# A change to a kernel

A Trainium2 kernel in raw Bass. Each change is traced through the code before it is run; then its result is given, and at the end why.

## The inputs

The reference program's inputs, by name, type and shape:

~~~text
x: float32 [4, 512, 128]
ctx_1024: float32 [4, 77, 128]
L0_xattn_Wq: float32 [128, 128]
L0_xattn_bq: float32 [128]
L0_xattn_Wk: float32 [128, 128]
L0_xattn_bk: float32 [128]
L0_xattn_Wv: float32 [128, 128]
L0_xattn_bv: float32 [128]
L0_xattn_Wo: float32 [128, 128]
L0_xattn_bo: float32 [128]
L0_ffn_w_router: float32 [8, 128]
L0_ffn_Wg: float32 [8, 256, 128]
L0_ffn_Wu: float32 [8, 256, 128]
L0_ffn_Wd: float32 [8, 128, 256]
L0_ffn_sg: float32 [256, 128]
L0_ffn_su: float32 [256, 128]
L0_ffn_sd: float32 [128, 256]
L1_attn_W_qkv: float32 [384, 128]
L1_xattn_ln_media_w: float32 [128]
L1_xattn_ln_media_b: float32 [128]
L1_xattn_ln_lat_w: float32 [128]
L1_xattn_ln_lat_b: float32 [128]
L1_xattn_Wq: float32 [128, 1024]
L1_xattn_bq: float32 [1024]
L1_xattn_Wkv: float32 [128, 2048]
L1_xattn_bkv: float32 [2048]
L1_xattn_Wout: float32 [1024, 128]
L1_xattn_bout: float32 [128]
L1_ffn_cn_w1: float32 [128, 128]
L1_ffn_cn_b1: float32 [128]
L1_ffn_cn_w2: float32 [128, 64]
L1_ffn_cn_b2: float32 [64]
L1_ffn_cn_w3: float32 [64, 32]
L1_ffn_cn_b3: float32 [32]
L1_ffn_cn_w4: float32 [32, 1]
L1_ffn_cn_b4: float32 [1]
L1_ffn_gc_w1: float32 [128, 64]
L1_ffn_gc_b1: float32 [64]
L1_ffn_gc_w2: float32 [64, 32]
L1_ffn_gc_b2: float32 [32]
L1_ffn_gc_w3: float32 [32, 1]
L1_ffn_gc_b3: float32 [1]
L1_ffn_adaptive_range: float32 [1]
~~~

## The kernel

This version passes the check below. Parts that the changes do not touch are left out, as marked.

~~~python
from contextlib import ExitStack
import concourse.bass as bass
from concourse import mybir
F32 = mybir.dt.float32
F32R = mybir.dt.float32r
U32 = mybir.dt.uint32
ACT = mybir.ActivationFunctionType
ALU = mybir.AluOpType
AX = mybir.AxisListType
P = 128
B, S, D = 4, 512, 128
NT = S // P
TILES = B * NT
CK = 77
NH = 16
DH = D // NH
DW = 64
INNER = NH * DW
NHP = NH // 2
PAIRS = B * NHP
KEYS = S + CK
KEYS_PAD = KEYS + 1
KB = (KEYS + P - 1) // P
E, HID = 8, 256
EXPERTS = E + 1
HB = HID // P
CYCLES = 3
CHUNKS = (NH * CK + P - 1) // P
HG = 4
HPG = NH // HG
# ... lines 31 to 36 left out
SCALE_W = DW ** -0.5
# ... lines 38 to 42 left out
def chunk_rows(c):
    return min(P, NH * CK - P * c)
def chunk_heads(c):
    first = P * c // CK
    return first, (P * c + chunk_rows(c) - 1) // CK - first + 1
def value_pieces():
    pieces = []
    for h in range(NH):
        at = CK * h
        while at < CK * (h + 1):
            c = at // P
            end = min(CK * (h + 1), P * (c + 1))
            pieces += [(h, c, at - CK * h, at - P * c, end - at)]
            at = end
    return pieces
def between0(tt):
    b, t = divmod(tt, NT)
# ... lines 60 to 89 left out
        for kind, b in between0(tt):
# ... lines 91 to 106 left out
def lane_v_tasks():
# ... lines 108 to 111 left out
        for kind, b in between0(tt):
# ... lines 113 to 120 left out
    t += [("kv", 0), ("kv", 1)] + [("oD", 0, h) for h in range(2)]
# ... lines 122 to 125 left out
            t += [("twist", c, b)]
    t += [("back", b) for b in range(B - 2, B)]
    return {key: n for n, key in enumerate(t)}
# ... lines 129 to 134 stand in the diff
NORM_STEPS = {(p, slot): (i, b) for p, b in LAT_STEPS.items() for i, slot in enumerate((1, 3, 4, 6))}
def step_tasks(p):
    t = {}
    if p + 2 < PAIRS:
        t[0], t[3], t[5] = [("Q", p + 2)], [("K", p + 2)], [("Kt", p + 2)]
    if p + 1 < PAIRS:
        t[6] = [("c", p + 1)]
    b, hp = divmod(p, NHP)
    if b + 1 < B and hp >= NHP - KB:
        j = hp - (NHP - KB)
        t[2] = [("V", b + 1, 2 * j)]
        t[7] = [("V", b + 1, 2 * j + 1)]
    if b == 0 and hp < NHP - KB:
# ... lines 148 to 157 stand in the diff
    if p in LAT_STEPS:
        t.setdefault(9, []).append(("latT", LAT_STEPS[p]))
    return t
def splits(tasks, slot):
    now = [(key, 0) for key in tasks.get(slot, []) if key[0] in ("Q", "K", "Kt")]
    return ([(key, 1) for key in tasks.get(slot - 1, []) if key[0] in ("Q", "K")] + now
            + [(key, 1) for key, _ in now if key[0] == "Kt"])
# ... lines 165 to 171 stand in the diff
        for slot in range(SLOTS):
            t += step_tasks(p).get(slot, [])
    return {key: n for n, key in enumerate(t + EPILOGUE)}
PJ = proj_tasks()
def decoder(nc, x, ctx, wq0, bq0, wk0, bk0, wv0, bv0, wo0, bo0, w_router, w_g, w_u, w_d, s_g, s_u, s_d, w_qkv,
# ... lines 177 to 179 left out
    with es:
        def sb(name, shape, dt=F32):
            return es.enter_context(nc.sbuf_tensor(name, shape, dt))
        def sem(name):
            return es.enter_context(nc.semaphore(name))
# ... lines 185 to 189 left out
        XT = sb("XT", [P, B, S])
        Y = sb("Y", [P, B, NT, D])
        big_at = nc.sbuf_base
        BIG = sb("BIG", [P, 6656])
# ... lines 194 to 198 left out
        MEDT = sb("MEDT", [P, B, KEYS_PAD - S])
# ... lines 200 to 203 left out
        ident = sb("ident", [P, P])
# ... lines 205 to 207 left out
        hmask = sb("hmask", [P, NH])
        hmask_s = sb("hmask_s", [P, NH])
# ... lines 210 to 233 left out
        v0x = sb("v0x", [CK, B, NH, DH + 1])
        mx0 = sb("mx0", [P, 2, NH])
        r0 = sb("r0", [P, 2, NH])
# ... lines 237 to 251 left out
        KVB = sb("KVB", [P, B, D + NH])
        qa_at = (nc.sbuf_base + 31) // 32 * 32
        QA = [[sb(f"QA{r}{h}", [P, S], F32R) for h in range(2)] for r in range(3)]
        KA = [[sb(f"KA{r}{h}", [P, KEYS_PAD], F32R) for h in range(2)] for r in range(3)]
        QB = [[sb(f"QB{r}{h}", [P, S], F32R) for h in range(2)] for r in range(3)]
        KBt = [[sb(f"KB{r}{h}", [P, KEYS_PAD], F32R) for h in range(2)] for r in range(3)]
        mxm = sb("mxm", [P, 2, 2, NT])
# ... lines 259 to 269 stand in the diff
            return nc.alloc_sbuf_tensor_at(name, shape, F32R, offset=at)
        UPHI = over("UPHI", reg_at, [P, 2, EXPERTS * HB, P])
        UPLO = over("UPLO", vxa_at, [P, 2, EXPERTS * HB, P])
        XHI = over("XHI", reg_at + 4 * (6400 - 2 * S), [P, 2, S])
        XLO = over("XLO", xt_at, [P, B, S])
        WQHI, WQLO = over("WQHI", big_at + 4 * 5184, [P, INNER]), over("WQLO", wq1_at, [P, INNER])
        MEDHI, MEDLO = over("MEDHI", big_at + 4 * 6208, [P, B, KEYS_PAD - S]), over("MEDLO", medt_at, [P, B, KEYS_PAD - S])
        WKVHI, WKVLO = over("WKVHI", big_at + 4 * 3072, [P, 2 * INNER]), over("WKVLO", reg_at + 4 * (6400 - 2 * INNER), [P, 2 * INNER])
        LATHI, LATLO = over("LATHI", x_odd_at, [P, B, S]), over("LATLO", xt_at, [P, B, S])
        DG = Y[:].rearrange("p b t d -> p b (t d)")
        RBv = BIG[:, 0:2048].rearrange("p (b n) -> p b n", b=B)
        EX = BIG[:, 2048:6144].rearrange("p (r t n) -> p r t n", r=2, t=NT)
        GX = REG[:, 0:1024].rearrange("p (r n) -> p r n", r=2)
        SM = BIG[:, 0:2 * NH * CK].rearrange("p (r n) -> p r n", r=2)
        PT0 = BIG[:, 2560:2560 + 2 * CHUNKS * P].rearrange("p (r c n) -> p r c n", r=2, c=CHUNKS)
        QT0 = vflat[:, 3 * NW:3 * NW + 2048].rearrange("p (b n) -> p b n", b=B)
        ctxT = vflat[:, 3 * NW + 2048:3 * NW + 2048 + B * CK].rearrange("p (b k) -> p b k", b=B)
        ctxn = vflat[0:CK, 3 * NW + 2048 + 2 * B * CK:3 * NW + 2048 + 2 * B * CK + B * D].rearrange("p (b d) -> p b d", b=B)
        KBD = nc.alloc_sbuf_tensor_at("KBD", [P, B, HPG, CK], F32, offset=qa_at)
        VBD = nc.alloc_sbuf_tensor_at("VBD", [P, CHUNKS, B, 3 * (DH + 1)], F32, offset=qa_at + 4 * B * HPG * CK)
        bv1b = BIG[:, 5120:5120 + NHP * P].rearrange("p (c n) -> p c n", c=NHP)
        C0, C0T = Y, XT
        SG = BIG[:, 0:2048].rearrange("p (r n) -> p r n", r=4)
        HX = BIG[:, 2048:5120].rearrange("p (r k n) -> p r k n", r=3, k=HB)
        QD = X_EVEN[:].rearrange("p (b t) n -> p b t n", b=B)
        KD = Y
        VXv = vflat[:, 3 * NW:3 * NW + B * NT * (D + 1)].rearrange("p (b t n) -> p b t n", b=B, t=NT)
        SQ = vflat[:, 3 * NW + B * NT * (D + 1):3 * NW + B * NT * (D + 1) + 2 * NT * D].rearrange("p (a t n) -> p a t n", a=2, t=NT)
        NSQ = 2 * NT * NH
        sums_at = 3 * NW + B * NT * (D + 1) + 2 * NT * D
        SSQ = [vflat[:, sums_at + NSQ * b:sums_at + NSQ * b + NSQ] for b in range(B - 1)] + [BIG[:, 6520:6520 + NSQ]]
# ... lines 301 to 307 stand in the diff
        H1 = BIG[:, 0:2048].rearrange("p (b n) -> p b n", b=B)
        H2 = BIG[:, 2048:4096].rearrange("p (b n) -> p b n", b=B)
        H3 = BIG[:, 4096:6144].rearrange("p (b n) -> p b n", b=B)
        TH = REG[:, 0:2048].rearrange("p (b n) -> p b n", b=B)
        CP = REG[:, 2048:4096].rearrange("p (b n) -> p b n", b=B)
        PS = es.enter_context(nc.psum_tensor("PS", [P, 8, 512], F32))
        def bank_a(n):
            return PS[:, 4 + n % 2, :]
        def bank_v(n):
            return PS[:, 6 + n % 2, :]
        x_in = [sem(f"x_in{b}") for b in range(B)]
        ctx_in, w0_in, moe_in, qkv_in, perc_in, cn_in, wkv_in = (sem(n) for n in ("ctx_in", "w0_in", "moe_in", "qkv_in", "perc_in", "cn_in", "wkv_in"))
        consts = sem("consts")
        a_full, a_free, v_full, v_free = (sem(n) for n in ("a_full", "a_free", "v_full", "v_free"))
        var_ready, rstd_ready, x_ready = sem("var_ready"), sem("rstd_ready"), sem("x_ready")
        dve_seq, act_seq = sem("dve_seq"), sem("act_seq")
        sq_ready, ss_ready, rn_ready, diag_ready = (sem(n) for n in ("sq_ready", "ss_ready", "rn_ready", "diag_ready"))
        dots_ready, sim_ready, exp_ready = sem("dots_ready"), sem("sim_ready"), sem("exp_ready")
        xr_ready = sem("xr_ready")
        wide_hi, wide_lo, lathi_ready, latlo_ready, med_ready = (sem(n) for n in ("wide_hi", "wide_lo", "lathi_ready", "latlo_ready", "med_ready"))
        uphi_ready, uplo_ready, xhi_ready, xlo_ready = (sem(n) for n in ("uphi_ready", "uplo_ready", "xhi_ready", "xlo_ready"))
        vbd_in, bv1_ready, setup_done = (sem(n) for n in ("vbd_in", "bv1_ready", "setup_done"))
        s0_ready, s0_sub, p0_ready = (sem(n) for n in ("s0_ready", "s0_sub", "p0_ready"))
        dl_ready, etop_ready = sem("dl_ready"), sem("etop_ready")
        g_ready, u_ready, silu_ready, h_ready = (sem(n) for n in ("g_ready", "u_ready", "silu_ready", "h_ready"))
        vx_ones, sqq_ready, ssq_ready, lnorm_ready, pow_ready, qkn_ready, spe_ready, sp_ready, kvb_ready = (
            sem(n) for n in ("vx_ones", "sqq_ready", "ssq_ready", "lnorm_ready", "pow_ready", "qkn_ready", "spe_ready", "sp_ready", "kvb_ready"))
        pj_full, pj_free, hi_ready, twin_ready = (sem(n) for n in ("pj_full", "pj_free", "hi_ready", "twin_ready"))
# ... lines 336 to 341 stand in the diff
        WIDE = ([(wq1s[:, 512 * n:512 * n + 512], WQHI[:, 512 * n:512 * n + 512], WQLO[:, 512 * n:512 * n + 512]) for n in range(2)]
                + [(MEDT[:], MEDHI[:], MEDLO[:])]
                + [(wkv1s[:, 512 * n:512 * n + 512], WKVHI[:, 512 * n:512 * n + 512], WKVLO[:, 512 * n:512 * n + 512]) for n in range(4)])
# ... lines 345 to 353 stand in the diff
                sp.dma_start(XS["0"][:, NT * b:NT * b + NT, :], x[b].rearrange("(t p) d -> p t d", p=P)).then_inc(x_in[b], 16)
            sp.dma_start(ctx_sb[:], ctx.rearrange("b k d -> k b d")).then_inc(ctx_in, 16)
            for dst, src in ((wq0s, wq0), (wk0s, wk0), (wv0s, wv0), (wo0s, wo0)):
# ... lines 357 to 372 left out
            sp.dma_start(b1s[:, 1, :], bkv1[:, 0:NHP]).then_inc(perc_in, 16)
            sp.dma_start(b1s[:, 2, :], bkv1[:, NHP:2 * NHP]).then_inc(perc_in, 16)
# ... lines 375 to 387 left out
            sp.wait_ge(v_free, LV["v0",] + 1)
            for h, c, k0, r0, n in value_pieces():
                at = (DH + 1) * (h - chunk_heads(c)[0])
                sp.dma_start(VBD[r0:r0 + n, c, :, at:at + DH + 1], v0x[k0:k0 + n, :, h, :]).then_inc(vbd_in, 16)
            sp.wait_ge(u_ready, B * EXPERTS * HB)
            sp.dma_start(wkv1s, wkv1).then_inc(wkv_in, 16)
            for p in range(PAIRS):
                r = p % 3
                sp.wait_ge(pj_free, PJ["c", p] + 1)
# ... lines 397 to 405 left out
        def _(pool):
            pool.memset(ident[:], 0.0).then_inc(consts, 1)
# ... lines 408 to 421 left out
            pool.affine_select(out=hmask[:], in_=hmask[:], compare_op=ALU.is_ge, fill=0.0, base=0,
                               pattern=[[-DH, NH]], channel_multiplier=1).then_inc(consts, 1)
            pool.wait_ge(consts, 15)
            pool.affine_select(out=hmask[:], in_=hmask[:], compare_op=ALU.is_ge, fill=0.0, base=DH - 1,
                               pattern=[[DH, NH]], channel_multiplier=-1).then_inc(consts, 1)
# ... lines 427 to 431 left out
            def settled(ins):
                setup[0] += 1
                ins.then_inc(setup_done, 1)
                pool.wait_ge(setup_done, setup[0])
# ... lines 436 to 461 left out
            pool.wait_ge(v_free, LV["cb0",] + 1)
            def residual0(b):
                pool.wait_ge(a_full, LA["xT", "B", b] + 1)
                pool.tensor_tensor(xtile("A", b), xtile("A", b), CB0[:].unsqueeze(1).broadcast_to([P, NT, D]), ALU.add).then_inc(xr_ready, 1)
            for b in range(B - 1):
                residual0(b)
            def split_x(b):
                pool.wait_ge(xhi_ready, b + 1)
                pool.wait_ge(v_full, LV["router", b] + 1)
                pool.tensor_tensor(XLO[:, b, :], XT[:, b, :], XHI[:, b % 2, :].bitcast(F32), ALU.subtract).then_inc(xlo_ready, 1)
            def split_w(e):
                pool.wait_ge(uphi_ready, e + 1)
                blocks = slice(HB * e, HB * e + HB)
# ... lines 475 to 494 left out
            def invert(b):
                pool.wait_ge(ssq_ready, b + 1)
                pool.tensor_tensor(SSQ[b], SSQ[b], half_neg[:, 0:1].broadcast_to([P, NSQ]), ALU.pow).then_inc(pow_ready, 1)
# ... lines 498 to 508 left out
            split_wide(4)
            rstd(("D", 0))
            rstd(("lat", 0))
            split_lat(0)
# ... lines 513 to 519 stand in the diff
                for h in range(2):
                    own, other = slice(DW * h, DW * h + DW), slice(DW * (1 - h), DW * (1 - h) + DW)
                    pool.wait_ge(hi_ready, 6 * p + {"Q": 0, "K": 2, "Kt": 4}[kind] + h + 1)
                    if kind == "Q":
                        dst, src = QB[r][h][own, :], QA[r][h][own, :]
                    elif kind == "K":
                        dst, src = KA[r][h][other, 0:S], KA[r][h][own, 0:S]
                    else:
                        dst, src = KA[r][h][other, S:KEYS_PAD], KA[r][h][own, S:KEYS_PAD]
                    pool.tensor_copy(dst, src.bitcast(F32)).then_inc(twin_ready, 1)
                    pool.wait_ge(twin_ready, 6 * p + {"Q": 0, "K": 2, "Kt": 4}[kind] + h + 1)
            def residual1(b):
                pool.wait_ge(x_ready, LN["lat", b] + 1)
                pool.tensor_tensor(xtile("D", b), xtile("D", b), CB1[:].unsqueeze(1).broadcast_to([P, NT, D]), ALU.add).then_inc(xr_ready, 1)
                pool.wait_ge(xr_ready, B + b + 1)
            def rstd_alone(key):
                rstd(key)
                pool.wait_ge(rstd_ready, LN[key] + 1)
# ... lines 538 to 546 stand in the diff
                for slot in range(SLOTS):
                    for key in step_tasks(p).get(slot, []):
                        if key[0] in ("Q", "K", "Kt"):
                            twins(key)
                    if p in LAT_STEPS:
                        if slot == 1:
                            rstd_alone(("D", LAT_STEPS[p]))
                        elif slot == 4:
                            rstd_alone(("lat", LAT_STEPS[p]))
                        elif slot == 8:
# ... lines 557 to 560 left out
                    if p % NHP == 1 and p > 1 and slot == 7:
                        rstd_alone(("E", p // NHP - 1))
# ... lines 563 to 566 left out
        @block.scalar
        def _(act):
# ... lines 569 to 576 left out
            for b in range(B):
                act.wait_ge(x_in[b], 16)
                for t in range(NT):
                    tt = NT * b + t
                    act.activation(BIG[:, 2048 + 128 * tt:2048 + 128 * tt + 128], XS["0"][:, tt, :], ACT.Square,
# ... lines 582 to 596 left out
            def exp0(tt):
                act.wait_ge(s0_sub, tt + 1)
                act.activation(SM[:, tt % 2, :], SM[:, tt % 2, :], ACT.Exp, scale=SCALE_N).then_inc(p0_ready, 1)
            def exp_top(b):
                act.wait_ge(dl_ready, b + 1)
                act.activation(etop[:, b, :], dl[:, b, :], ACT.Exp).then_inc(etop_ready, 1)
# ... lines 603 to 615 left out
            for tt in range(TILES):
                if tt >= 2:
                    act.wait_ge(v_full, LV["pv0", tt - 2] + 1)
# ... lines 619 to 663 left out
            for n in range(B * EXPERTS * HB):
# ... lines 665 to 667 left out
                act.activation(SG[:, n % 4, :], PS[:, n % 2, :], ACT.Silu).then_inc(silu_ready, 1)
# ... lines 669 to 678 left out
                if n == HB * EXPERTS + 2:
                    act.wait_ge(v_full, LV["cb1",] + 1)
# ... lines 681 to 688 left out
            def soft_exp(b):
                act.wait_ge(qkn_ready, b + 1)
                act.activation(QD[:, b], QD[:, b], ACT.Exp).then_inc(spe_ready, 1)
                act.activation(KD[:, b], KD[:, b], ACT.Exp).then_inc(spe_ready, 1)
            def soft_ln(b):
                act.wait_ge(spe_ready, 2 * b + 2)
                act.activation(QD[:, b], QD[:, b], ACT.Ln, bias=ones[:, 0:1])
                act.activation(KD[:, b], KD[:, b], ACT.Ln, bias=ones[:, 0:1]).then_inc(sp_ready, 1)
            def latents(b):
# ... lines 698 to 703 stand in the diff
                soft_ln(b)
            last = B - 1
            evac(("qT", 0), QTD[:, 0, :])
            evac(("qT", 1), QTD[:, 1, :])
            act.wait_ge(v_full, LV["down", B - 1, E] + 1)
# ... lines 709 to 714 left out
            act.activation(SSQ[last], SSQ[last], ACT.Ln, scale=LN_SCALE).then_inc(act_seq, 1)
            act.wait_ge(act_seq, 1)
            act.activation(SSQ[last], SSQ[last], ACT.Exp, scale=-0.5, bias=lnb[:]).then_inc(lnorm_ready, 1)
# ... lines 718 to 720 left out
            def hi(key, h):
                kind, p = key
                r, hp = p % 3, p % NHP
                n = PJ[key]
                own = slice(DW * h, DW * h + DW)
                act.wait_ge(pj_full, n + 1)
                if p >= 3 and kind == "Q" and h == 0:
                    act.wait_ge(sw_ready, SLOTS * (p - 2))
                if kind == "Q":
                    dst, width, bias = QA[r][h][own, :], S, b1s[own, 0, hp:hp + 1]
                elif kind == "K":
                    dst, width, bias = KA[r][h][own, 0:S], S, b1s[own, 1, hp:hp + 1]
                else:
                    dst, width, bias = KA[r][h][own, S:KEYS_PAD], KEYS_PAD - S, b1s[own, 1, hp:hp + 1]
                act.activation(dst, PS[own, 6 + n % 2, 0:width], ACT.Identity, bias=bias).then_inc(hi_ready, 1)
# ... lines 736 to 741 stand in the diff
                        hi(key, h)
                elif key[0] == "soft":
                    for b in range(2, B):
# ... lines 745 to 747 left out
                elif key[0] == "qT":
                    evac(key, QTD[:, key[1], :])
            for p in range(STEPS):
                tasks = step_tasks(p)
                for slot in range(SLOTS):
                    g = SLOTS * p + slot
                    j = slot % KB
                    rows = min(P, KEYS - P * j)
                    act.wait_ge(sw_ready, g + 1)
                    if g >= 4:
                        act.wait_ge(pv_ready, g - 3)
# ... lines 759 to 766 stand in the diff
            act.wait_ge(cn_in, N_CN)
            global_layers = ((gact1[:], 64, ACT.Gelu, 1.0 / S, gnb[0:64, 0:1]), (gact2[:], 32, ACT.Gelu, 1.0, gnb[0:32, 1:2]),
                             (gth[:], P, ACT.Tanh, 0.5, cbias[:, 1:2]))
            layers = ((H1, ACT.Gelu, 1.0, cnb[:, 0:1]), (H2, ACT.Gelu, 1.0, cnb[:, 1:2]),
                      (H3, ACT.Gelu, 1.0, cnb[:, 2:3]), (TH, ACT.Tanh, 0.5, cbias[:, 0:1]))
            for c, group, layer in [(c, group, layer) for c in range(CYCLES) for group in coupling_groups(c) for layer in range(4)]:
                dst, func, scale, bias = layers[layer]
                for b in group:
# ... lines 775 to 778 left out
                    evac(("cn", c, layer, b), dst[:, b, :], func=func, scale=scale, bias=bias)
                if c == 0 and layer < 3:
                    if layer == 2:
                        act.wait_ge(coef_ready, 1)
                    gdst, rows, func, scale, bias = global_layers[layer]
                    evac(("gn", layer), gdst, rows=rows, cols=B, func=func, scale=scale, bias=bias)
        @block.vector
        def _(dve):
            count = [0]
            def link(ins):
                count[0] += 1
                ins.then_inc(dve_seq, 1)
                dve.wait_ge(dve_seq, count[0])
            def norm_stats(key, src, rows=P):
# ... lines 793 to 795 left out
                link(ins)
                for t in range(NT):
                    ins = dve.bn_aggr(out=mv[0:rows, n, t, :], in_=st[0:rows, n % 2, t, :])
                link(ins)
                dve.tensor_scalar_add(ve[0:rows, n, :], mv[0:rows, n, :, 1], LN_EPS).then_inc(var_ready, 1)
            def norm_apply(key, src, dst, rows=P):
                n = LN[key]
                dve.wait_ge(rstd_ready, n + 1)
                for t in range(NT):
                    ins = dve.tensor_scalar(dst[0:rows, t, :], src[0:rows, t, :], mv[0:rows, n, t, 0:1], rs[0:rows, n, t:t + 1],
                                            ALU.subtract, ALU.mult)
# ... lines 807 to 815 left out
            for b in range(B):
                dve.wait_ge(rn_ready, b + 1)
                dve.tensor_tensor(DG[:, b, :].rearrange("p (t n) -> p t n", t=NT), ident[:].unsqueeze(1).broadcast_to([P, NT, P]),
                                  rn[:, NT * b:NT * b + NT].unsqueeze(2).broadcast_to([P, NT, P]), ALU.mult).then_inc(diag_ready, 1)
            def sims(b):
                for j in range(NT):
# ... lines 822 to 826 left out
                    if b >= 2:
                        dve.wait_ge(v_full, LV["oA", b - 2] + 1)
                    dve.tensor_tensor(EX[:, b % 2, j, :], PS[:, j, :], GX[:, n % 2, :], ALU.mult).then_inc(sim_ready, 1)
            def out_a(b):
# ... lines 831 to 834 left out
                dve.wait_ge(v_full, n + 1)
# ... lines 836 to 842 left out
            def context0():
                n = LV["k0",]
                dve.wait_ge(v_full, n + 1)
# ... lines 846 to 851 left out
                dve.wait_ge(v_full, n + 1)
                dve.tensor_copy(v0x[:, :, :, 0:DH], bank_v(n)[0:CK, :].rearrange("p (b h d) -> p b h d", b=B, h=NH)).then_inc(v_free, 1)
                n = LV["cb0",]
                dve.wait_ge(v_full, n + 1)
# ... lines 856 to 868 left out
            def max_sub(tt):
# ... lines 870 to 876 left out
                dve.tensor_tensor(SM[:, r, :].rearrange("p (a h k) -> p a h k", a=HG, h=HPG), scores,
                                  top0.unsqueeze(3).broadcast_to([P, HG, HPG, CK]), ALU.subtract).then_inc(s0_sub, 1)
            def y_b(b):
                n = LV["yB", b]
                dve.wait_ge(v_full, n + 1)
# ... lines 882 to 885 left out
            def divide0(tt):
                b, t = divmod(tt, NT)
                n = LV["pv0", tt]
                dve.wait_ge(v_full, n + 1)
                o = bank_v(n)[:, 0:NH * (DH + 1)].rearrange("p (h d) -> p h d", h=NH)
                link(dve.reciprocal(r0[:, tt % 2, :], o[:, :, DH]))
                dve.tensor_tensor(C0[:, b, t, :].rearrange("p (h d) -> p h d", h=NH), o[:, :, 0:DH],
                                  r0[:, tt % 2, :].unsqueeze(2).broadcast_to([P, NH, DH]), ALU.mult).then_inc(v_free, 1)
            def route(b):
                n = LV["router", b]
                dve.wait_ge(v_full, n + 1)
# ... lines 897 to 926 left out
                    norm_apply(("B", tt // NT - 1), Y[:, tt // NT - 1], xtile("B", tt // NT - 1))
# ... lines 928 to 936 left out
            def gate(n):
# ... lines 938 to 940 left out
                if e_all >= 3:
                    dve.wait_ge(v_full, LV["down", (e_all - 3) // EXPERTS, (e_all - 3) % EXPERTS] + 1)
                dve.tensor_tensor(HX[:, e_all % 3, k, :], PS[:, 2 + n % 2, :], SG[:, n % 4, :], ALU.mult).then_inc(h_ready, 1)
# ... lines 944 to 947 left out
            def scale_qk(b):
# ... lines 949 to 955 left out
                ins.then_inc(qkn_ready, 1)
            def accumulate(e_all):
                b, e = divmod(e_all, EXPERTS)
                n = LV["down", b, e]
                dve.wait_ge(v_full, n + 1)
# ... lines 961 to 977 left out
            for e_all in range(B * EXPERTS):
# ... lines 979 to 986 left out
                if e_all == 0:
                    norm_apply(("B", B - 1), Y[:, B - 1], xtile("B", B - 1))
                    combine(B - 2)
                    dve.wait_ge(perc_in, N_PERC)
                    dve.tensor_copy(bv1b, b1s[:, 2, :].unsqueeze(2).broadcast_to([P, NHP, P])).then_inc(bv1_ready, 1)
# ... lines 992 to 994 left out
                if e_all == BIAS_ROW:
                    n = LV["cb1",]
                    dve.wait_ge(v_full, n + 1)
                    dve.tensor_tensor(CB1[:], bank_v(n)[:, 0:D], bout1s[:], ALU.add).then_inc(v_free, 1)
            def gather_kv(b, kv, freed, n):
                dve.tensor_tensor(KVB[:, b, 0:D].rearrange("p (h d) -> p h d", h=NH), kv[:, 0:D].rearrange("p (h d) -> p h d", h=NH),
                                  hmask_s[:].unsqueeze(2).broadcast_to([P, NH, DH]), ALU.mult)
                dve.tensor_scalar_add(kse[:, b:b + 1], kv[:, D:D + 1], KSUM_EPS).then_inc(freed, 1)
                dve.wait_ge(freed, n + 1)
                dve.tensor_scalar_mul(KVB[:, b, D:D + NH], hmask[:], kse[:, b:b + 1]).then_inc(kvb_ready, 1)
# ... lines 1005 to 1019 left out
            def latent_norm(i, b):
                if i == 0:
                    link(dve.tensor_tensor(Y[:, b], Y[:, b], xtile("C", b), ALU.add))
                    norm_stats(("D", b), Y[:, b])
                elif i == 1:
                    apply_d(("D", b))
                elif i == 2:
# ... lines 1027 to 1030 left out
            for b in range(2):
                n = LV["kv", b]
                dve.wait_ge(v_full, n + 1)
                gather_kv(b, bank_v(n), v_free, n)
            for h in range(2):
                n = LV["oD", 0, h]
                dve.wait_ge(v_full, n + 1)
# ... lines 1038 to 1045 left out
            def lo(key, h):
                kind, p = key
                r, hp = p % 3, p % NHP
                n = PJ[key]
                dve.wait_ge(hi_ready, 6 * p + {"Q": 0, "K": 2, "Kt": 4}[kind] + h + 1)
                rows, other = slice(DW * h, DW * h + DW), slice(DW * (1 - h), DW * (1 - h) + DW)
                if kind == "Q":
                    lead, dst, width, bias = QA[r][h][rows, :], QA[r][h][other, :], S, b1s[rows, 0, hp:hp + 1]
                elif kind == "K":
                    lead, dst, width, bias = KA[r][h][rows, 0:S], KBt[r][h][rows, 0:S], S, b1s[rows, 1, hp:hp + 1]
                else:
                    width = KEYS_PAD - S
                    lead, dst, bias = KA[r][h][rows, S:KEYS_PAD], KBt[r][h][rows, S:KEYS_PAD], b1s[rows, 1, hp:hp + 1]
                ins = dve.scalar_tensor_tensor(dst, PS[rows, 6 + n % 2, 0:width], bias, lead.bitcast(F32), ALU.add, ALU.subtract)
                if h == 1:
                    ins.then_inc(pj_free, 1)
            def value(key):
                _, b, u = key
# ... lines 1064 to 1074 stand in the diff
                dve.wait_ge(pj_full, n + 1)
                if p >= 2:
                    dve.wait_ge(c_in[(p - 2) % 3], 32 * ((p - 2) // 3 + 1))
                dve.tensor_scalar_mul(crow[:, p % 2, :], PS[0:2 * NT, 6 + n % 2, 0:P], -1.0).then_inc(pj_free, 1)
            def task(key):
                kind = key[0]
                n = PJ[key]
                if kind == "V":
                    value(key)
                elif kind == "c":
                    c_rows(key)
                elif kind == "kv":
                    dve.wait_ge(pj_full, n + 1)
                    gather_kv(key[1], PS[:, 6 + n % 2, :], pj_free, n)
                elif kind == "oD":
                    _, b, h = key
                    dve.wait_ge(pj_full, n + 1)
                    quotient_d(b, h, PS[:, 6 + n % 2, :]).then_inc(pj_free, 1)
                    dve.wait_ge(pj_free, n + 1)
# ... lines 1094 to 1102 stand in the diff
                    dve.wait_ge(xr_ready, B + b + 1)
                    dve.tensor_tensor(Y[:, b], PS[:, 6 + n % 2, :].rearrange("p (t d) -> p t d", t=NT), xtile("D", b), ALU.add).then_inc(pj_free, 1)
            def maxima(p, u):
                h, m = divmod(u, 5)
                g = 10 * p + u
                dve.wait_ge(mu_full, g + 1)
                if m < NT:
                    dve.tensor_reduce(mxm[:, p % 2, h, m:m + 1], PS[:, 2 + g % 2, :], AX.X, ALU.max).then_inc(mu_free, 1)
                else:
                    dve.tensor_reduce(mxt[:, p % 2, h, :], PS[:, 2 + g % 2, 0:NT * (KEYS_PAD - S)].rearrange("p (t k) -> p t k", t=NT),
                                      AX.X, ALU.max).then_inc(mu_free, 1)
                    dve.wait_ge(mu_free, g + 1)
# ... lines 1115 to 1128 stand in the diff
                elif key[0] in ("Q", "K", "Kt"):
                    for h in range(2):
                        lo(key, h)
                elif key[0] in ("soft", "qT"):
                    continue
                else:
                    task(key)
            for p in range(STEPS):
                tasks = step_tasks(p)
                for slot in range(SLOTS):
# ... lines 1139 to 1148 stand in the diff
                        latent_norm(*NORM_STEPS[p, slot])
                    if p % NHP == 1 and p > 1:
                        b = p // NHP - 1
                        if slot == 7:
                            dve.wait_ge(pj_free, PJ["yE", b] + 1)
                            norm_stats(("E", b), Y[:, b])
                        elif slot == 8:
                            norm_apply(("E", b), Y[:, b], xtile("E", b))
                    for key in tasks.get(slot, []):
# ... lines 1158 to 1169 stand in the diff
            for b in range(B):
                dve.wait_ge(a_free, LA["xT", "F", b] + 1)
                dve.tensor_reduce(gsum[:, b:b + 1], FS[:, b, :], AX.X, ALU.add).then_inc(gs_ready, 1)
            dve.wait_ge(a_free, LA["gn", 2] + 1)
            link(dve.tensor_scalar(cB[:], gth[:], ar1[:], 0.7, ALU.mult, ALU.mult))
            link(dve.tensor_scalar_add(cB[:], cB[:], 0.1))
            def back(b):
                n = LV["back", b]
                dve.wait_ge(v_full, n + 1)
# ... lines 1179 to 1183 left out
            for c in range(CYCLES):
                for b in range(B):
# ... lines 1186 to 1189 left out
                    link(dve.tensor_scalar(CP[:, b, :], TH[:, b, :], cA[:], cB[:, b:b + 1], ALU.mult, ALU.add))
                    n = LV["twist", c, b]
                    dve.wait_ge(v_full, n + 1)
                    dve.tensor_tensor(CP[:, b, :], CP[:, b, :], bank_v(n), ALU.mult).then_inc(v_free, 1)
# ... lines 1194 to 1198 left out
        @block.tensor
        def _(pe):
# ... lines 1201 to 1205 left out
            def lane_v(key, emit):
                n = LV[key]
                if n >= 2:
                    pe.wait_ge(v_free, n - 1)
                emit(bank_v(n)).then_inc(v_full, 1)
            def mm(dst, lhsT, rhs, start=True, stop=True, **kw):
                return pe.matmul(dst, lhsT, rhs, start=start, stop=stop, **kw)
# ... lines 1213 to 1228 left out
            def dots(b):
# ... lines 1230 to 1232 left out
                for j in range(NT):
                    if b:
                        pe.wait_ge(sim_ready, NT * (b - 1) + j + 1)
                    mm(PS[:, j, :], XT[:, b, P * j:P * j + P], XT[:, b, :]).then_inc(dots_ready, 1)
# ... lines 1237 to 1245 left out
            def context0():
# ... lines 1247 to 1256 left out
                pe.wait_ge(setup_done, 1)
# ... lines 1258 to 1281 left out
            def scores0(tt):
# ... lines 1283 to 1286 left out
                else:
                    pe.wait_ge(v_free, LV["k0",] + 1)
# ... lines 1289 to 1308 left out
            def c_t(b):
                pe.wait_ge(v_free, LV["pv0", NT * b + NT - 1] + 1)
# ... lines 1311 to 1347 left out
            def up(e_all):
# ... lines 1349 to 1354 left out
                for k in range(HB):
# ... lines 1356 to 1358 left out
                    product(PS[:, n % 2, :], UPHI[:, 0, HB * e + k, :], UPLO[:, 0, HB * e + k, :], *parts).then_inc(g_ready, 1)
                    if n >= 2:
                        pe.wait_ge(h_ready, n - 1)
                    product(PS[:, 2 + n % 2, :], UPHI[:, 1, HB * e + k, :], UPLO[:, 1, HB * e + k, :], *parts).then_inc(u_ready, 1)
# ... lines 1363 to 1408 left out
            def sum_kv(b, bank):
                for t in range(NT):
                    ins = mm(bank[:, 0:D + 1], KD[:, b, t, :], VXv[:, b, t, :], start=t == 0, stop=t == NT - 1)
# ... lines 1412 to 1415 left out
            def half_d(b, h, bank):
                for t in range(2):
                    tt = 2 * h + t
                    ins = mm(bank[:, (D + NH) * t:(D + NH) * (t + 1)], QTD[:, b, P * tt:P * tt + P], KVB[:, b, :])
                return ins
            for b in range(2):
                turn_q(b)
                lane_v(("kv", b), lambda bank: sum_kv(b, bank))
# ... lines 1424 to 1430 left out
            pe.wait_ge(v_free, LV["oD", 0, 1] + 1)
            pe.wait_ge(silu_ready, B * EXPERTS * HB)
            pe.wait_ge(wide_lo, 5)
            def s_wide(p, slot):
                g = SLOTS * p + slot
                h, j = divmod(slot, KB)
                r, rows = p % 3, min(P, KEYS - P * j)
                if g == 0:
                    pe.wait_ge(setup_done, N_E_OPERANDS)
# ... lines 1440 to 1444 left out
                dst = PS[0:rows, g % 2, :]
                mm(dst, KA[r][h][:, P * j:P * j + rows], QA[r][h][:], stop=False)
                mm(dst, KBt[r][h][:, P * j:P * j + rows], QB[r][h][:], start=False).then_inc(sw_ready, 1)
            def pv(g):
                p, slot = divmod(g, SLOTS)
                h, j = divmod(slot, KB)
                b, hp = divmod(p, NHP)
                head = 2 * p + h
                rows = min(P, KEYS - P * j)
                pe.wait_ge(pw_ready, g + 1)
                if j == 0 and head >= 2:
                    pe.wait_ge(on_ready, head - 1)
                if j == 0 and hp == 0 and h == 0:
# ... lines 1458 to 1467 stand in the diff
                if u == 0:
                    pe.wait_ge(twin_ready, 6 * (p + 1))
                    pe.wait_ge(pj_free, PJ["Kt", p] + 1)
                if g >= 2:
                    pe.wait_ge(mu_free, g - 1)
                if m < NT:
                    mm(PS[:, 2 + g % 2, :], QA[r][h][:, P * m:P * m + P], KA[r][h][:, 0:S]).then_inc(mu_full, 1)
                else:
                    w = KEYS_PAD - S
                    for t in range(NT):
                        ins = mm(PS[:, 2 + g % 2, w * t:w * t + w], QA[r][h][:, P * t:P * t + P], KA[r][h][:, S:KEYS_PAD])
                    ins.then_inc(mu_full, 1)
            def task(key):
                n = PJ[key]
                if n >= 2:
                    pe.wait_ge(pj_free, n - 1)
                bank = PS[:, 6 + n % 2, :]
                kind = key[0]
                if kind in ("Q", "K", "Kt"):
                    b, hp = divmod(key[1], NHP)
                    pe.wait_ge(latlo_ready, b + 1)
                    cols = slice(P * hp, P * hp + P)
                    if kind == "Q":
                        ins = product(bank, WQHI[:, cols], WQLO[:, cols], LATHI[:, b, :], LATLO[:, b, :])
                    elif kind == "K":
                        ins = product(bank, WKVHI[:, cols], WKVLO[:, cols], LATHI[:, b, :], LATLO[:, b, :])
                    else:
                        ins = product(bank[:, 0:KEYS_PAD - S], WKVHI[:, cols], WKVLO[:, cols], MEDHI[:, b, :], MEDLO[:, b, :])
                elif kind == "V":
# ... lines 1497 to 1499 left out
                    j, half = divmod(u, 2)
                    cols = slice(INNER + 512 * half, INNER + 512 * half + 512)
# ... lines 1502 to 1504 left out
                elif kind == "kv":
                    ins = sum_kv(key[1], bank)
                elif kind == "oD":
# ... lines 1508 to 1511 left out
                elif kind == "latT":
                    b = key[1]
                    pe.wait_ge(x_ready, LN["lat", b] + 1)
                    for t in range(NT):
                        ins = pe.transpose(bank[:, P * t:P * t + P], LAT[:, b, t, :], ident[:])
                elif kind == "c":
# ... lines 1518 to 1531 stand in the diff
                ins.then_inc(pj_full, 1)
            for key in PROLOGUE:
                if key[0] == "max":
                    max_unit(0, key[1])
                elif key[0] == "soft":
                    continue
                elif key[0] == "qT":
                    turn_q(key[1])
                else:
                    task(key)
            for p in range(STEPS):
                tasks = step_tasks(p)
                for slot in range(SLOTS):
                    s_wide(p, slot)
                    if p + 1 < PAIRS:
                        for u in MAX_UNITS.get(slot, []):
                            max_unit(p + 1, u)
                    if SLOTS * p + slot:
                        pv(SLOTS * p + slot - 1)
# ... lines 1551 to 1564 stand in the diff
            def back(b):
                pe.wait_ge(state_ready, B * (CYCLES - 1) + b + 1)
                lane_v(("back", b), transposes([FS[:, b, P * t:P * t + P] for t in range(NT)]))
            layers = ((cn1, FS), (cn2, H1), (cn3, H2), (cn4, H3))
            for c, group, layer in [(c, group, layer) for c in range(CYCLES) for group in coupling_groups(c) for layer in range(4)]:
                w, src = layers[layer]
                if c == 0 and layer == 3:
                    pe.wait_ge(pj_free, len(PJ))
                for b in group:
# ... lines 1574 to 1576 left out
                    elif c == 0 and layer == 0:
# ... lines 1578 to 1582 left out
                    lane_a(("cn", c, layer, b), lambda bank: mm(bank, w[:], src[:, b, :]))
                    if layer == 3:
                        lane_v(("twist", c, b), lambda bank: mm(bank, twist[:], FS[:, b, :]))
                if c == 0 and layer < 3:
# ... lines 1587 to 1591 left out
                    lane_a(("gn", layer), lambda bank: mm(bank[0:rows, 0:B], gw[:], gsrc[:]))
# ... lines 1593 to 1603 left out
def kernel(**inputs):
# ... lines 1605 to 1620 left out
    for name in _INS:
# ... lines 1622 to 1624 left out
        args.append(nc.dram_tensor(f"in_{name}", a.shape, mybir.dt.from_np(a.dtype), kind="ExternalInput").ap())
    args.append(nc.dram_tensor("out", (B, S, D), F32, kind="ExternalOutput").ap())
# ... lines 1627 to 1629 left out
~~~

## The check

Each version is built for the chip and then run in the instruction-level simulator with its race detector on. The run must end, and the outputs must be finite and agree with the reference within bounds. A version can fail by a data race, a semaphore race, a deadlock, NaN or inf, wrong values, a read of memory that it has not written, or a refusal by the build. The simulator fills memory that was never written with NaN and refuses most reads of bytes that still belong to an earlier tile.

## Change 1, to the kernel above

~~~diff
--- before.py
+++ after.py
@@ -129,6 +129,8 @@
 LA, LV = lane_a_tasks(), lane_v_tasks()
 SLOTS = 2 * KB
 STEPS = PAIRS
+HEAD_SLOTS = {2: 1, 7: 0}
+YE_SLOT = 4
 MAX_UNITS = {0: [0], 1: [1, 2], 2: [3, 4], 3: [5, 6], 4: [7], 5: [8, 9]}
 OD_STEPS = {(0, 8): (1, 0), (0, 9): (1, 1), (2, 9): (2, 0), (3, 9): (2, 1), (5, 9): (3, 0), (6, 9): (3, 1)}
 LAT_STEPS = {1: 1, 4: 2, 7: 3}
@@ -148,10 +150,8 @@
         for slot, j in ((2, 2 * hp), (7, 2 * hp + 1)):
             if j < KB:
                 t[slot] = [("V", 0, 2 * j + 1)]
-    if p:
-        t[8] = [("oT", p - 1)]
     if b and hp == 0:
-        t[9] = [("yE", b - 1)]
+        t[YE_SLOT] = [("yE", b - 1)]
     for slot in range(8, SLOTS):
         if (p, slot) in OD_STEPS:
             t.setdefault(slot, []).append(("oD",) + OD_STEPS[p, slot])
@@ -165,7 +165,7 @@
 PROLOGUE = ([("Q", 0), ("K", 0), ("Kt", 0), ("soft",), ("V", 0, 0), ("max", 0), ("max", 1), ("V", 0, 2), ("max", 2), ("max", 3),
              ("V", 0, 4), ("max", 4), ("max", 5), ("V", 0, 6), ("max", 6), ("max", 7), ("V", 0, 8), ("max", 8), ("max", 9),
              ("qT", 2), ("c", 0), ("kv", 2), ("Q", 1), ("qT", 3), ("K", 1), ("kv", 3), ("Kt", 1)])
-EPILOGUE = [("oT", PAIRS - 1), ("yE", B - 1)]
+EPILOGUE = [("yE", B - 1)]
 def proj_tasks():
     t = [key for key in PROLOGUE if key[0] not in ("max", "soft", "qT")]
     for p in range(STEPS):
@@ -259,11 +259,12 @@
         mxt = sb("mxt", [P, 2, 2, NT])
         cmx = sb("cmx", [P, 2, 2, NT])
         crow = sb("crow", [2 * NT, 2, P])
-        rden = sb("rden", [P, 2, NT])
         vxa_at = nc.sbuf_base
-        VXA = sb("VXA", [P, 2, KB, NH, DW + 1])
+        NV = KB * NH * DW
+        VXA = sb("VXA", [P, 2 * KB * NH * (DW + 1)])
+        ones_before, ones_behind = slice(0, DW), slice(DW + 2 * NV, 2 * DW + 2 * NV)
         NW = HB * EXPERTS * D
-        vflat = VXA[:].rearrange("p a j h d -> p (a j h d)")
+        vflat = VXA[:, :]
         up_weights = vflat[:, 0:2 * NW].rearrange("p (a k d) -> p a k d", a=2, d=P)
         wgT, wuT, wdT = (vflat[:, NW * n:NW * n + NW].rearrange("p (k d) -> p k d", d=P) for n in range(3))
         def over(name, at, shape):
@@ -301,7 +302,7 @@
         QTD = XT
         LAT, LATT = Y, XT
         PX = BIG[:, 0:2048].rearrange("p (r n) -> p r n", r=4)
-        CT = BIG[:, 2048:2048 + 2 * NT * P].rearrange("p (r t n) -> p r t n", r=2, t=NT)
+        RD = BIG[:, 2048:2048 + S]
         OT = REG[:, 0:NHP * S].rearrange("p (c n) -> p c n", c=NHP)
         wkv1s = REG[:, 6400 - 2 * INNER:6400]
         FS = XT
@@ -336,6 +337,7 @@
         mu_full, mu_free, cm_ready = (sem(n) for n in ("mu_full", "mu_free", "cm_ready"))
         c_in = [sem(f"c_in{r}") for r in range(3)]
         sw_ready, pw_ready, pv_ready, on_ready = (sem(n) for n in ("sw_ready", "pw_ready", "pv_ready", "on_ready"))
+        ln_ready, rd_ready = sem("ln_ready"), sem("rd_ready")
         gs_ready, coef_ready, state_ready, out_sem = (sem(n) for n in ("gs_ready", "coef_ready", "state_ready", "out_sem"))
         block = es.enter_context(nc.Block())
         N_W0, N_MOE, N_QKV, N_PERC, N_CN = 16 * 8, 16 * 6, 16 * 2, 16 * 10, 16 * 15
@@ -345,9 +347,16 @@
         N_CONST = 20
         N_VBD = 16 * len(value_pieces())
         N_POOL = 23
-        N_E_OPERANDS = 20
+        N_E_OPERANDS = 21
         def xtile(k, b):
             return XS[k][:, NT * b:NT * b + NT, :]
+        def value_at(b, j, head):
+            return DW + NV * (b % 2) + DW * (NH * j + head)
+        def value_and_ones(b, j, head, rows):
+            at = value_at(b, j, head)
+            first, second = (at, ones_behind.start) if head % 2 == 0 else (ones_before.start, at)
+            block = VXA[0:rows, first:first + DW]
+            return bass.AP(block.tensor, block.offset, [block.ap[0], (second - first, 2), (1, DW)])
         @block.sync
         def _(sp):
             for b in range(B):
@@ -513,7 +522,9 @@
             split_wide(5)
             split_wide(6)
             pool.wait_ge(v_full, LV["down", B - 1, E] + 1)
-            settled(pool.memset(VXA[:, 0, :, :, DW:DW + 1], 1.0))
+            pool.wait_ge(qkn_ready, B - 1)
+            settled(pool.memset(VXA[:, ones_before], 1.0))
+            settled(pool.memset(VXA[:, ones_behind], 1.0))
             def twins(key):
                 kind, p = key
                 r = p % 3
@@ -538,9 +549,6 @@
             for key in PROLOGUE:
                 if key[0] in ("Q", "K", "Kt"):
                     twins(key)
-                elif key == ("kv", B - 1):
-                    pool.wait_ge(pj_full, PJ["kv", B - 1] + 1)
-                    settled(pool.memset(VXA[:, 1, :, :, DW:DW + 1], 1.0))
             pool.wait_ge(v_free, LV["cb1",] + 1)
             residual1(0)
             for p in range(STEPS):
@@ -698,6 +706,7 @@
                 evac(("latT", b), LATT[:, b, :], func=ACT.Identity, scale=lnw[:, 2:3], bias=lnw[:, 3:4])
                 act.wait_ge(a_free, LA["latT", b] + 1)
                 act.activation(LATHI[:, b, :], LATT[:, b, :], ACT.Copy).then_inc(lathi_ready, 1)
+            act.preload_act_table_set("natural_log_exp_and_others")
             for b in range(2):
                 soft_exp(b)
             for b in range(2):
@@ -736,6 +745,15 @@
             def lat_lead(b):
                 act.wait_ge(pj_free, PJ["latT", b] + 1)
                 act.activation(LATHI[:, b, :], LATT[:, b, :], ACT.Copy).then_inc(lathi_ready, 1)
+            def head_sums(head):
+                h = head % 2
+                own, sums = slice(DW * h, DW * h + DW), slice(DW * (1 - h), DW * (1 - h) + DW)
+                act.wait_ge(pv_ready, KB * (head + 1))
+                if head >= 2:
+                    act.wait_ge(on_ready, head - 1)
+                act.activation(RD[own, :], PS[sums, 4 + h, :], ACT.Ln).then_inc(ln_ready, 1)
+                act.wait_ge(ln_ready, head + 1)
+                act.activation(RD[own, :], RD[own, :], ACT.Exp, scale=-1.0).then_inc(rd_ready, 1)
             for key in PROLOGUE:
                 if key[0] in ("Q", "K", "Kt"):
                     for h in range(2):
@@ -759,8 +777,11 @@
                     act.activation(PX[0:rows, g % 4, :], PS[0:rows, g % 2, :], ACT.Exp, scale=SCALE_W).then_inc(pw_ready, 1)
                     for key, h in splits(tasks, slot):
                         hi(key, h)
+                    if slot in HEAD_SLOTS and 2 * p - HEAD_SLOTS[slot] >= 0:
+                        head_sums(2 * p - HEAD_SLOTS[slot])
                     if slot == 1 and p - 1 in LAT_STEPS:
                         lat_lead(LAT_STEPS[p - 1])
+            head_sums(2 * PAIRS - 1)
             act.wait_ge(on_ready, 2 * PAIRS)
             for b in range(B - 1):
                 evac(("xT", "F", b), FS[:, b, :])
@@ -1064,11 +1085,13 @@
                 n = PJ[key]
                 j, half = divmod(u, 2)
                 rows = min(P, KEYS - P * j)
-                if b < 2 and u == 0:
-                    dve.wait_ge(setup_done, N_E_OPERANDS + b)
+                if b == 0 and u == 0:
+                    dve.wait_ge(setup_done, N_E_OPERANDS)
+                if b == 1 and u == 0:
+                    dve.wait_ge(pj_full, PJ["kv", B - 1] + 1)
                 dve.wait_ge(pj_full, n + 1)
-                dve.tensor_copy(VXA[0:rows, b % 2, j, 8 * half:8 * half + 8, 0:DW],
-                                PS[0:rows, 6 + n % 2, :].rearrange("p (h d) -> p h d", h=8)).then_inc(pj_free, 1)
+                at = value_at(b, j, 8 * half)
+                dve.tensor_copy(VXA[0:rows, at:at + 8 * DW], PS[0:rows, 6 + n % 2, :]).then_inc(pj_free, 1)
             def c_rows(key):
                 p = key[1]
                 n = PJ[key]
@@ -1094,9 +1117,6 @@
                 elif kind == "latT":
                     dve.wait_ge(pj_full, n + 1)
                     dve.tensor_scalar(LATT[:, key[1], :], PS[:, 6 + n % 2, :], lnw[:, 2:3], lnw[:, 3:4], ALU.mult, ALU.add).then_inc(pj_free, 1)
-                elif kind == "oT":
-                    dve.wait_ge(pj_full, n + 1)
-                    dve.tensor_copy(OT[:, key[1] % NHP, :], PS[:, 6 + n % 2, :]).then_inc(pj_free, 1)
                 else:
                     b = key[1]
                     dve.wait_ge(pj_full, n + 1)
@@ -1115,14 +1135,12 @@
                     dve.tensor_tensor(cmx[:, p % 2, h, :], mxm[:, p % 2, h, :], mxt[:, p % 2, h, :], ALU.max).then_inc(cm_ready, 1)
             def head_out(head):
                 p, h = divmod(head, 2)
-                b = p // NHP
-                o = PS[:, 4 + head % 2, 0:NT * (DW + 1)].rearrange("p (t d) -> p t d", t=NT)
-                dve.wait_ge(pv_ready, KB * (head + 1))
-                link(dve.reciprocal(rden[:, head % 2, :], o[:, :, DW]))
-                if p >= 2:
-                    dve.wait_ge(pj_full, PJ["oT", p - 2] + 1)
-                dve.tensor_tensor(CT[:, p % 2, :, DW * h:DW * h + DW], o[:, :, 0:DW],
-                                  rden[:, head % 2, :].unsqueeze(2).broadcast_to([P, NT, DW]), ALU.mult).then_inc(on_ready, 1)
+                b, hp = divmod(p, NHP)
+                own = slice(DW * h, DW * h + DW)
+                dve.wait_ge(rd_ready, head + 1)
+                if b and hp == 0:
+                    dve.wait_ge(pj_full, PJ["yE", b - 1] + 1)
+                dve.tensor_tensor(OT[own, hp, :], PS[own, 4 + h, :], RD[own, :], ALU.mult).then_inc(on_ready, 1)
             for key in PROLOGUE:
                 if key[0] == "max":
                     maxima(0, key[1])
@@ -1139,10 +1157,8 @@
                     if p + 1 < PAIRS:
                         for u in MAX_UNITS.get(slot, []):
                             maxima(p + 1, u)
-                    if slot == 0 and p:
-                        head_out(2 * p - 1)
-                    if slot == KB:
-                        head_out(2 * p)
+                    if slot - 1 in HEAD_SLOTS and 2 * p - HEAD_SLOTS[slot - 1] >= 0:
+                        head_out(2 * p - HEAD_SLOTS[slot - 1])
                     for key, h in splits(tasks, slot - 1):
                         lo(key, h)
                     if (p, slot) in NORM_STEPS:
@@ -1158,12 +1174,11 @@
                         if key[0] not in ("Q", "K", "Kt"):
                             task(key)
             head_out(2 * PAIRS - 1)
-            task(EPILOGUE[0])
             dve.wait_ge(cn_in, N_CN)
             dve.tensor_scalar_mul(cbias[:, 0:1], cnb[:, 3:4], 0.5)
             dve.tensor_scalar_mul(cA[:], ar1[:], 0.3)
             dve.tensor_scalar_mul(cbias[:, 1:2], gnb[:, 2:3], 0.5).then_inc(coef_ready, 1)
-            task(EPILOGUE[1])
+            task(EPILOGUE[0])
             dve.wait_ge(pj_free, PJ["yE", B - 1] + 1)
             norm_stats(("E", B - 1), Y[:, B - 1])
             norm_apply(("E", B - 1), Y[:, B - 1], xtile("E", B - 1))
@@ -1458,10 +1473,7 @@
                     pe.wait_ge(pj_free, PJ["V", b, 2 * KB - (1 if b else 2)] + 1)
                 if j == 0 and h == 0 and p == NHP // 2:
                     pe.wait_ge(pj_free, PJ["V", 0, 2 * KB - 1] + 1)
-                for t in range(NT):
-                    ins = mm(PS[:, 4 + head % 2, (DW + 1) * t:(DW + 1) * (t + 1)], PX[0:rows, g % 4, P * t:P * t + P],
-                             VXA[0:rows, b % 2, j, 2 * hp + h, :], start=j == 0 and t == 0, stop=j == KB - 1, skip_group_check=True)
-                ins.then_inc(pv_ready, 1)
+                mm(PS[:, 4 + h, :], value_and_ones(b, j, 2 * hp + h, rows), PX[0:rows, g % 4, :], start=j == 0, stop=j == KB - 1).then_inc(pv_ready, 1)
             def max_unit(p, u):
                 h, m = divmod(u, 5)
                 g, r = 10 * p + u, p % 3
@@ -1518,14 +1530,9 @@
                     p = key[1]
                     pe.wait_ge(cm_ready, 2 * (p + 1))
                     ins = pe.transpose(bank[0:2 * NT, 0:P], cmx[:, p % 2].rearrange("p h t -> p (h t)"), ident[:])
-                elif kind == "oT":
-                    p = key[1]
-                    pe.wait_ge(on_ready, 2 * (p + 1))
-                    for t in range(NT):
-                        ins = pe.transpose(bank[:, P * t:P * t + P], CT[:, p % 2, t, :], ident[:])
                 else:
                     b = key[1]
-                    pe.wait_ge(pj_free, PJ["oT", NHP * b + NHP - 1] + 1)
+                    pe.wait_ge(on_ready, 2 * NHP * (b + 1))
                     for t in range(NT):
                         for c in range(NHP):
                             ins = mm(bank[:, P * t:P * t + P], OT[:, c, P * t:P * t + P], wout1s[:, c, :], start=c == 0, stop=c == NHP - 1)
@@ -1551,14 +1558,13 @@
                     for key in tasks.get(slot, []):
                         task(key)
             pv(SLOTS * STEPS - 1)
-            task(EPILOGUE[0])
             def input_f(b):
                 pe.wait_ge(x_ready, LN["E", b] + 1)
                 lane_a(("xT", "F", b), transposes(tiles_of(xtile("E", b))))
             pe.wait_ge(on_ready, 2 * PAIRS)
             for b in range(B - 1):
                 input_f(b)
-            task(EPILOGUE[1])
+            task(EPILOGUE[0])
             pe.wait_ge(cn_in, N_CN)
             pe.wait_ge(setup_done, N_POOL)
             global_layers = ((gn1, gsum, 64), (gn2, gact1, 32), (gn3, gact2, P))
~~~

### Trace

1. The diff, in order.
- Constants: `HEAD_SLOTS = {2: 1, 7: 0}` and `YE_SLOT = 4`. The `("oT", p-1)` task in slot 8 goes. `("yE", b-1)` moves from slot 9 to slot 4, and EPILOGUE loses its oT.
- SBUF: `rden` goes. VXA is flat, with 64 ones columns at each end. RD = BIG[:, 2048:2560] replaces CT.
- Semaphores `ln_ready` and `rd_ready` are new. N_E_OPERANDS goes 20 to 21. `value_at` and `value_and_ones` are new.
- Pool: two early memsets replace one early and one late, with a wait on `qkn_ready`.
- ACT: a table preload, and `head_sums` in slots 2 and 7 and after the loop.
- DVE: `value` copies flat, the oT evacuation goes, and `head_out` writes OT directly.
- PE: `pv` becomes one matmul into bank 4+h, the oT transposes go, and yE waits on `on_ready`.

2. VXA layout. KB=5, so NV = 5·16·64 = 5120. The buffer has 2·5·16·65 = 10400 words. Ones sit at 0:64 and 10304:10368, and values at 64:5184 and 5184:10304. Everything is inside. For an even head `first = at` and `second = 10304`; for an odd head 0 and `at`. Both block steps are positive, and each gives 2·64 = 128 stationary columns. The partition dim is kept from `block.ap[0]`.

3. Do the early ones overwrite live bytes? NW=2304, VXv is 6912:8976, SQ ends at 10000, and SSQ[0..2] is 10000:10384. The rear ones lie in SSQ[2] (10256:10384). `pool.wait_ge(qkn_ready, B - 1)` needs three `scale_qk` calls, so SSQ[2] has been used. The front ones lie in the weights, covered by the wait on the last `down`. Values of b=0 end at 5184, below VXv. Values of b=1 overlap VXv, and `dve.wait_ge(pj_full, PJ["kv", B - 1] + 1)` covers its last reader. Setup counts: 20 with one memset becomes 21 with two, and the late one is gone, so N_POOL=23 still adds up.

4. pv and the sums. Even head: output rows 0:64 hold values and 64:128 sums; odd is mirrored. `head_sums` reads `PS[sums, 4+h]` and writes `RD[own]`; `head_out` multiplies `PS[own]` by `RD[own]`. The halves agree. The output is [128,512] fp32, one bank, with `start` at j=0 only, as the Trainium skill's PSUM page requires; here there is one group per bank. ACT Ln to Exp is joined by `ln_ready`, and DVE by `rd_ready`. Reuse of RD and the bank by head waits `on_ready >= head-1`, so head-2 is finished. RD replaces part of CT over HX; its last PE readers precede every pv in PE order, and ACT waits `pv_ready`.

5. Could the new waits deadlock? Head 2p-1 ends with pv(10p-1), issued in PE slot 0. ACT sums it in slot 2, and DVE finishes it in slot 3. PE needs it for yE in slot 4 and for pv(10p+5) in slot 6. Head 2p ends with pv(10p+4) in PE slot 5, ACT slot 7, DVE slot 8; PE needs it in slot 1 of p+1. At the end `head_sums(63)` precedes `head_out(63)`. No cycle appears.

6. OT reuse. At p=8, `head_out(16)` in DVE slot 8 waits `pj_full` of yE 0, issued in PE slot 4. Later heads of that batch follow on DVE. The yE matmuls wait `on_ready >= 16(b+1)`. This is ordered.

7. What does slot 4 do to the `pj_free` count? PE assumes releases in PJ order: `if n >= 2: pe.wait_ge(pj_free, n - 1)`. Each release comes from DVE. Take p=8: `t[0]=Q(10)`, `t[3]=K(10)`, `t[4]=yE(0)`, `t[5]=Kt(10)`. Let PJ of K be n, so yE is n+1 and Kt is n+2. The bank of K and of Kt is 6+n%2.

8. DVE order. `splits(tasks, slot - 1)` is processed in slot. At DVE slot 4 the argument is 3, giving (K,0), so `lo(K,0)` runs with no increment (`if h == 1`). Then `for key in tasks.get(slot, [])` runs yE, ending `.then_inc(pj_free, 1)`. At DVE slot 5 the argument is 4, giving (K,1) from `slot - 1` = 3, so `lo(K,1)` reads PS[64:128, 6+n%2, 0:512] and increments. Before yE the count is n; after yE it is n+1, although K is only half read.

9. Did the earlier schedule have this? Tasks stood in slots 2, 6, 7, 8, 9. Q's half 1 comes in DVE slot 2 before that slot's tasks, and both halves of Kt come in DVE slot 6 before `c`. Slot 4 held nothing, so releases stayed in order. The move is what breaks it.

10. Is Kt's write held by something else? PE slot 5 runs `s_wide(8,5)`, max units 8 and 9, pv(84), then Kt. Unit 9 waits for `mu_free` of unit 7, from DVE slot 4. pv(84) waits `pw_ready` 85, the ACT exp of slot 4; ACT's `hi(K,1)` comes after that exp. Kt waits `pj_free >= n+1`, met by yE, and `latlo_ready`, long met. None follows `hi(K,1)` or `lo(K,1)`. Lines 1440 to 1444 of `s_wide` are left out; no printed line supplies the order.

11. Consequence: PE writes columns 0:78 of bank 6+n%2 on all 128 partitions, while ACT `hi(K,1)` or DVE `lo(K,1)` may still read rows 64:128. On DVE, `lo(K,1)` also stands behind maxima 8 and 9, so the window is wide. The Trainium skill's PSUM page calls a TensorE write beside another engine's access in one bank and quadrant a collision. It recurs at p=16 and p=24, where K(18) and K(26) exist.

12. Which kind? Every `pj_free` increment comes from DVE in a fixed order, so the semaphore itself is not raced; its value means the wrong bank. The forecast is unordered access to PSUM at step 8, before any output is compared. The value layout, ones, RD and OT accesses close.

Verdict before the run: it fails with a data race (chance of passing: 5 in 100).

### Result

The version was refused by the build.

~~~text
AssertionError: matmul: the stationary operand (lhsT) lowers to [[10400, 128], [10240, 2], [1, 64]], which must be a [K, M] pattern with exactly one free dimension (got 3 dims including the partition dim); slice or rearrange lhsT so its free dims merge (the compiler back end: "RHS AP can only have one free dimension")
  line 1214, in decoder: @block.tensor
  line 1557, in _: pv(SLOTS * p + slot - 1)
  line 1476, in pv: mm(PS[:, 4 + h, :], value_and_ones(b, j, 2 * hp + h, rows), PX[0:rows, g % 4, :], start=j == 0, stop=j == KB - 1).then_inc(pv_ready, 1)
  line 1227, in mm: return pe.matmul(dst, lhsT, rhs, start=start, stop=stop, **kw)
~~~

## Trying a fix

The message rejects the stationary operand of the matmul in `pv`. `value_and_ones` hand-builds `[block.ap[0], (second - first, 2), (1, DW)]`. At the first call `at` is 64 and `second` is 10304: the step is 10240, the row 10400 words. The blocks are not adjacent, so `[10240, 2]` and `[1, 64]` cannot merge into the one permitted free dimension. The change's ones columns set this off. Each block must be its own contiguous stationary operand, writing its own 64 output rows; both have whole quadrants, so `start` at `j == 0` clears only its own. Adjacent ones for every pair would need a larger buffer. Behind the refusal stands the fault of steps 8 to 11: `YE_SLOT = 4` releases yE between K's halves. Slot 7 has no half open.

~~~diff
--- before.py
+++ after.py
@@ -131,5 +131,5 @@
 STEPS = PAIRS
 HEAD_SLOTS = {2: 1, 7: 0}
-YE_SLOT = 4
+YE_SLOT = 7
 MAX_UNITS = {0: [0], 1: [1, 2], 2: [3, 4], 3: [5, 6], 4: [7], 5: [8, 9]}
 OD_STEPS = {(0, 8): (1, 0), (0, 9): (1, 1), (2, 9): (2, 0), (3, 9): (2, 1), (5, 9): (3, 0), (6, 9): (3, 1)}
@@ -356,6 +356,5 @@
             at = value_at(b, j, head)
             first, second = (at, ones_behind.start) if head % 2 == 0 else (ones_before.start, at)
-            block = VXA[0:rows, first:first + DW]
-            return bass.AP(block.tensor, block.offset, [block.ap[0], (second - first, 2), (1, DW)])
+            return VXA[0:rows, first:first + DW], VXA[0:rows, second:second + DW]
         @block.sync
         def _(sp):
@@ -1474,5 +1473,7 @@
                 if j == 0 and h == 0 and p == NHP // 2:
                     pe.wait_ge(pj_free, PJ["V", 0, 2 * KB - 1] + 1)
-                mm(PS[:, 4 + h, :], value_and_ones(b, j, 2 * hp + h, rows), PX[0:rows, g % 4, :], start=j == 0, stop=j == KB - 1).then_inc(pv_ready, 1)
+                for part, weights in enumerate(value_and_ones(b, j, 2 * hp + h, rows)):
+                    ins = mm(PS[DW * part:DW * part + DW, 4 + h, :], weights, PX[0:rows, g % 4, :], start=j == 0, stop=j == KB - 1)
+                ins.then_inc(pv_ready, 1)
             def max_unit(p, u):
                 h, m = divmod(u, 5)
~~~

Each operand now lowers to one unit-step free dimension of 64, and the one `pv_ready` increment stays on the later matmul, so counts hold. yE in slot 7 follows K, Kt and c and precedes `head_out(2 * p)` in DVE slot 8, so it closes the early release without a cycle. No SBUF is added. The remaining risk is two open accumulation groups in one bank, and an output starting at partition 64. Both fit the quadrant rule. Chance of passing: 77 in 100.

The patched version passed the check.

The run confirms that the three hunks together pass; it was not made on a chip. No run tested the `YE_SLOT` hunk alone, so the fault at slot 4 rests on the code, and in part on lines that are left out: lines 1440 to 1444 of `s_wide` could hold a wait that orders Kt's write. The patch cures the refusal but gives up the single matmul per `pv` and yE's slot 4. "would need a larger buffer" holds only with both batches' values kept: 5·8·192·2 = 15360 words; one batch takes 7680, at the cost of double-buffering.

## Why change 1 failed

The rule comes from the message: `lhsT` must be a [K, M] pattern with exactly one free dimension. Before the change the stationary operand was a plain `PX` slice, and the values with their ones column were the moving operand. For yE, `pj_free` counts releases and cannot say which bank was freed, so releases must come in PJ order. Before the change slot 4 held no task, which kept that order.

On a chip. The build refuses this version, so no program exists and nothing reaches a chip.

The trace in hindsight. The forecast was right that the version fails and wrong about the kind: it named a data race, and the build refused the version. Step 2 went wrong. It counted "2·64 = 128 stationary columns" and noted positive steps, but never asked whether the two free dimensions of the `bass.AP` line merge into one. Two blocks of 64 merge only at a step of 64.

Steps 7 to 11 describe a second fault, which no run showed, because a build refusal comes before any race. The count in steps 7 and 8 holds on the printed code, and the patched version avoids that order with `YE_SLOT = 7`. Step 12 drew the verdict from this fault alone, without testing whether the build accepts the new operand.

To carry over. When a change gives a matmul a new stationary pattern, hand-built or made by slicing and rearranging, write out its [step, count] pairs and check that the free dimensions merge into one, before checking any ordering.
